# A change to a kernel

A Trainium2 kernel in raw Bass for eight cores. Each change is traced through the code before it is run; then its result is given, and at the end why.

## The inputs

From the reference program:

~~~python
kernel_name = 'mk_seq_postln_d1_jaxref_1024_54949a'
def setup_inputs(seed: int = 0):
    np.random.seed(seed)
    _w = jnp.asarray
    def _L0_attn_setup():
        import jax, jax.numpy as jnp
        import numpy as np
        DT = 1.0
        N_HEAD = 16
        key = jax.random.key(seed)
        ks = jax.random.split(key, 10)
        B, T, D = (2, 2048, 1024)
        s = 1.0 / np.sqrt(D)
        return {'x': jax.random.normal(ks[0], (B, T, D), dtype=jnp.float32), 'Wq': jax.random.uniform(ks[1], (D, D), jnp.float32, -s, s), 'bq': jnp.zeros((D,), jnp.float32), 'Wk': jax.random.uniform(ks[2], (D, D), jnp.float32, -s, s), 'bk': jnp.zeros((D,), jnp.float32), 'Wv': jax.random.uniform(ks[3], (D, D), jnp.float32, -s, s), 'bv': jnp.zeros((D,), jnp.float32), 'Wo': jax.random.uniform(ks[4], (D, D), jnp.float32, -s, s), 'bo': jnp.zeros((D,), jnp.float32), 'alpha': jnp.float32(0.01)}
    _L0_attn_in = _L0_attn_setup()
    def _L0_ffn_setup():
        import jax, jax.numpy as jnp
        import numpy as np
        BLOCK = 16
        _GRID = jnp.array([0.0, 0.5, 1.0, 1.5, 2.0, 3.0, 4.0, 6.0], dtype=jnp.float32)
        _MID = jnp.array([0.25, 0.75, 1.25, 1.75, 2.5, 3.5, 5.0], dtype=jnp.float32)
        def fp4_quant_dequant(x):
            shape = x.shape
            xb = x.reshape(shape[:-1] + (shape[-1] // BLOCK, BLOCK))
            scale = jnp.max(jnp.abs(xb), axis=-1, keepdims=True) / 6.0
            scale = jnp.maximum(scale, jnp.float32(1e-12))
            xn = xb / scale
            idx = jnp.searchsorted(_MID, jnp.abs(xn))
            q = _GRID[idx] * jnp.sign(xn) * scale
            return q.reshape(shape)
        def fp4_linear(x, w):
            xq = fp4_quant_dequant(x)
            wq = fp4_quant_dequant(w)
            return jnp.einsum('bsk,nk->bsn', xq, wq)
        key = jax.random.key(seed)
        k1, k2, k3, k4 = jax.random.split(key, 4)
        H, I = (1024, 2816)
        x = jax.random.normal(k1, (4, 4096, H), dtype=jnp.float32)
        w_gate = jax.random.normal(k2, (I, H), dtype=jnp.float32) * 0.02
        w_up = jax.random.normal(k3, (I, H), dtype=jnp.float32) * 0.02
        w_down = jax.random.normal(k4, (H, I), dtype=jnp.float32) * 0.02
        return {'x': x, 'w_gate': w_gate, 'w_up': w_up, 'w_down': w_down}
    _L0_ffn_in = _L0_ffn_setup()
    _d = {
        "L0_attn_x": _L0_attn_in["x"],
        "L0_attn_Wq": _L0_attn_in["Wq"],
        "L0_attn_bq": _L0_attn_in["bq"],
        "L0_attn_Wk": _L0_attn_in["Wk"],
        "L0_attn_bk": _L0_attn_in["bk"],
        "L0_attn_Wv": _L0_attn_in["Wv"],
        "L0_attn_bv": _L0_attn_in["bv"],
        "L0_attn_Wo": _L0_attn_in["Wo"],
        "L0_attn_bo": _L0_attn_in["bo"],
        "L0_attn_alpha": _L0_attn_in["alpha"],
        "L0_ffn_w_gate": _L0_ffn_in["w_gate"],
        "L0_ffn_w_up": _L0_ffn_in["w_up"],
        "L0_ffn_w_down": _L0_ffn_in["w_down"],
    }
    _x0 = _d["L0_attn_x"]
    _d["L0_attn_x"] = jax.random.normal(jax.random.fold_in(jax.random.key(seed), 1), (8, 2048, 1024), dtype=_x0.dtype)
    del _x0
    return _d
~~~

## The kernel

This version passes the check below. Parts that the changes do not touch are left out, as marked.

~~~python
import numpy as np
import concourse.bass as bass
import concourse.mybir as mybir
from concourse.bass_utils import run_bass_kernel_spmd
from contextlib import ExitStack
F32 = mybir.dt.float32
BF16 = mybir.dt.bfloat16
U16 = mybir.dt.uint16
AF = mybir.ActivationFunctionType
ALU = mybir.AluOpType
AX = mybir.AxisListType
T = 2048
D = 1024
NP = 8
NTT = T // 128
NCT = D // 128
QC = 512
NQC = T // QC
I_FF = 2816
HF = I_FF // 2
NIT = I_FF // 128
# ... lines 22 to 30 left out
class Tok:
    def __init__(self, sem, at, seq):
        self.sem = sem
        self.at = at
        self.seq = seq
        self.val = None
class Prog:
# ... lines 38 to 41 left out
        self.seq = 0
    def op(self, eng, at, fn, waits=(), sem=None, k=1, signal=True):
        self.seq += 1
        if sem is None and signal:
            sem = self.own[eng]
        tok = Tok(sem, at, self.seq) if sem is not None else None
        waits = [t for t in waits if t is not None]
        for t in waits:
            assert (t.at, t.seq) < (at, self.seq), (eng, t.at, at)
        self.ops[eng].append((at, self.seq, fn, waits, sem, k, tok))
        return tok
    def finish(self):
        for eng in self.ENGS:
            self.ops[eng].sort(key=lambda o: (o[0], o[1]))
            for (_, _, _, _, sem, k, tok) in self.ops[eng]:
                if sem is not None:
                    sem.n += k
                    tok.val = sem.n
    def emit(self, eng, e):
        done = {}
        for (_, _, fn, waits, sem, k, _) in self.ops[eng]:
            need = {}
            for t in waits:
                if t.val > need.get(t.sem, (0,))[0]:
                    need[t.sem] = (t.val, t.sem.h)
# ... lines 67 to 71 left out
            if sem is not None:
                i.then_inc(sem.h, k)
def build_program():
# ... lines 75 to 90 left out
    out_h = dram("out", [T, D], F32, "ExternalOutput")
    x1_d = dram("x1_scr", [T, D], F32, "Internal")
    x1q_d = dram("x1q_scr", [T, D], BF16, "Internal")
    hq_d = dram("hq_scr", [T, I_FF], BF16, "Internal")
    wgs_d = dram("wg_scr", [NIT, 128, D], BF16, "Internal")
    wus_d = dram("wu_scr", [NIT, 128, D], BF16, "Internal")
# ... lines 97 to 99 left out
    with es:
        for e, n in (("tensor", "sT"), ("vector", "sV"), ("scalar", "sA"), ("gpsimd", "sG")):
            p.own[e] = Sem(nc, es, n)
        sem = lambda n: Sem(nc, es, n)
        sems = lambda n, k: [Sem(nc, es, f"{n}{i}") for i in range(k)]
        BASE = 16384
        KB = 1024
        def sb(name, cols, dt, off):
            size = cols * (4 if dt == F32 else 2)
            assert off % 32 == 0 and BASE + off + size <= 229344, (name, off, size)
            return nc.alloc_sbuf_tensor_at(name, [128, cols], dt, offset=BASE + off).ap()
        O_C = 0
# ... lines 112 to 126 stand in the diff
        bvb = sb("bvb", D, F32, O_C + 5 * KB)
        tab = sb("tab", 1944, F32, O_C + 9 * KB)
        xT = sb("xTs", NCT * T, BF16, O_X).rearrange("p (q c t) -> p q c t", q=NQC, t=QC)
        attnT = sb("attnT", NP * T, BF16, O_AT).rearrange("p (c t) -> p c t", t=T)
# ... lines 131 to 149 stand in the diff
        qr = sb("qr", 88, F32, O_QZ + 22528)
        qs = sb("qs", 88, F32, O_QZ + 22880)
        ring = [sb(f"ring{i}", D, F32, O_X + 4 * KB * i) for i in range(4)]
        wo = sb("wos", NCT * D, BF16, O_X + 16 * KB).rearrange("p (c d) -> p c d", d=D)
        wdT = sb("wdT", NIT * D, BF16, O_X + 20 * KB).rearrange(
            "p (q i d) -> p q i d", i=NIT, d=128)
        wgT = sb("wgT", NIT * D, BF16, O_R1).rearrange("p (n c i) -> p n c i", c=NCT, i=128)
        wuT = sb("wuT", NIT * D, BF16, O_R1 + 44 * KB).rearrange(
            "p (n c i) -> p n c i", c=NCT, i=128)
        O_Z = O_R1 + 88 * KB
        hb = [sb(f"hb{i}", HF, F32, O_Z + 5632 * i) for i in range(3)]
        hq = [sb(f"hq{i}", HF, BF16, O_Z + 16896 + 2816 * i) for i in range(2)]
        hqT = [sb(f"hqT{i}", I_FF, BF16, O_Z + 22528 + 5632 * i).rearrange(
# ... lines 163 to 170 stand in the diff
        fr = sb("fr", 88, F32, O_C + 15 * KB)
# ... lines 172 to 179 stand in the diff
        TE, DV, AC, PO, SP = "tensor", "vector", "scalar", "gpsimd", "sync"
        op = p.op
        def quant_chain(src, xn, o, F, r, s):
            nb = F // 16
# ... lines 184 to 186 left out
            hi = xn.bitcast(U16)[:, 1::2]
            u = o.bitcast(U16)
            k = F / 1024.0
            return [
                (1.22 * k, lambda e: e.tensor_reduce(
                    out=r, in_=blk(src), axis=AX.X, op=ALU.max, apply_absolute_value=True)),
                (0.22, lambda e: e.tensor_scalar(
                    out=s, in0=r, scalar1=S_MUL, scalar2=S_MIN, op0=ALU.mult, op1=ALU.max)),
                (0.56 * k, lambda e: e.reciprocal(out=r, in_=s)),
                (1.23 * k, lambda e: e.scalar_tensor_tensor(
                    out=blk(xn), in0=blk(src), scalar=X_MUL, in1=bc(r),
                    op0=ALU.mult, op1=ALU.mult)),
                (0.69 * k, lambda e: e.tensor_scalar(
                    out=u, in0=hi, scalar1=32.0, scalar2=None, op0=ALU.add)),
# ... lines 201 to 206 left out
        d_x = sems("dX", 4)
        d_w = sems("dW", 2)
        d_v = sem("dWV")
        t_x, t_w, t_v = {}, {}, {}
        def load_x(c, a):
            t_x[c] = op(PO, a, lambda e: e.dma_start(
                out=xT[:, c], in_=xT_h[c].rearrange("p (c t) -> p c t", t=QC)),
                sem=d_x[c], k=16)
        def load_qk(hp, a, free):
            s = hp % 2
            for w, h in ((0, wq_h), (1, wk_h)):
                t_w[hp] = op(PO, a, lambda e, w=w, h=h: e.dma_start(
                    out=wqk[s][w], in_=h[hp].rearrange("p (c m) -> p c m", m=128)),
                    [free], sem=d_w[s], k=16)
        def load_v(g, a, free):
            t_v[g] = op(PO, a, lambda e: e.dma_start(
# ... lines 223 to 228 left out
        load_x(2, -100)
        load_x(3, -99)
        load_qk(1, -98, None)
        d_c = sem("dC")
# ... lines 233 to 240 stand in the diff
        for r0 in (0, 32):
            t_o = op(SP, -96, lambda e, r0=r0: e.dma_start(
                out=bof[r0:r0 + 1, :], in_=bo_h), [t_x[0]], sem=d_o, k=16)
        iota = lambda c0, pat, base, cm: op(
            PO, -97, lambda e: e.iota(out=tab[:, c0[0]:c0[1]], pattern=pat, base=base,
                                      channel_multiplier=cm,
                                      allow_small_or_imprecise_dtypes=True))
        iota((0, 896), [[1, 896]], -384, -1)
        iota((896, 1408), [[1, 512]], 0, 0)
        iota((1408, 1920), [[-1, 512]], 511, 0)
# ... lines 251 to 257 stand in the diff
        t1 = op(DV, -95.5, lambda e: e.tensor_scalar(
            out=aneg, in0=aneg, scalar1=-1.0, scalar2=None, op0=ALU.mult), [t_c])
        t2 = op(DV, -95.5, lambda e: e.scalar_tensor_tensor(
            out=tab, in0=tab, scalar=-1.0, in1=tab, op0=ALU.mult, op1=ALU.max), [t_i])
        t3 = op(AC, -95, lambda e: e.activation(
            out=tab, in_=tab, func=AF.Exp, scale=aneg[:, 0:1]), [t1, t2])
        t_tab = op(DV, -94, lambda e: e.tensor_scalar(
            out=tab[:, 896:1920], in0=tab[:, 896:1920], scalar1=0.125, scalar2=None,
            op0=ALU.mult), [t3])
        toep = tab[:, 0:896]
        strB = tab[:, 896:1408]
# ... lines 269 to 281 stand in the diff
        W0 = 2.6
        def at(u, j):
            x = 16 * u + j
            if x < 0:
                return x
            return x * W0 if x < 16 else 16 * W0 + (x - 16)
# ... lines 288 to 316 stand in the diff
        pfree = [([], -1e9), ([], -1e9)]
# ... lines 318 to 323 stand in the diff
        av_last = {}
        sd_exp = [None, None]
        sd_n = [0]
        sd_list, exp_put = [], set()
        def put_proj(job, keys):
            kind, a_, b_ = job
# ... lines 330 to 332 left out
            pt = sc_ps[2][:, bank * 512:(bank + 1) * 512]
            if kind == "V":
                g, tt = a_, b_
                need = [t_x[tt // 4], t_v[g]]
            else:
                hp, c = a_, b_
                need = [t_x[c], t_w[hp]]
            tok = None
            kk = fa + 0.02
            for i in range(NCT):
                kk = max(kk, keys[i])
                if kind == "V":
                    fn = lambda e, i=i: e.matmul(
                        out=pt, lhsT=xT[:, tt // 4, i, (tt % 4) * 128:(tt % 4 + 1) * 128],
                        rhs=wvs[:, i, :], start=(i == 0), stop=(i == NCT - 1))
                else:
                    w = wqk[hp % 2][0 if kind == "Q" else 1]
                    fn = lambda e, i=i, w=w: e.matmul(
                        out=pt, lhsT=w[:, i, :], rhs=xT[:, c, i, :],
                        start=(i == 0), stop=(i == NCT - 1))
                last = i == NCT - 1
                tok = op(TE, kk, fn, ft + need if i == 0 else [], signal=last)
# ... lines 355 to 385 stand in the diff
            proj_last["all"] = tok
            if kind == "Q" and c == 3 and hp + 2 < NP:
# ... lines 388 to 427 stand in the diff
                f = op(DV, km, lambda e: e.tensor_tensor(
# ... lines 429 to 435 stand in the diff
                s_tok[(u, j)] = (f, SD[n], n, km, None)
            else:
                s_tok[(u, j)] = (tok, pt, None, k0, buf)
                free_at[buf] = 1e9
        pt_n = [0]
        pt_free = [None] * PTR
        evac = {}
        norm = {}
        ex_last = [-50.0]
        av_at = [-50.0]
        def put_exp(u, j):
            hp, qc = units[u]
            kt = tiles[u][j]
            exp_put.add((u, j))
            tok, src, n, a0, buf = s_tok[(u, j)]
            k0 = max(ex_last[0] + 0.02, at(u, j) + 1.0, a0 + 0.05)
            ri = pt_n[0] % PTR
            pt_n[0] += 1
            if pt_free[ri] is not None:
                k0 = max(k0, pt_free[ri].at + 0.02)
            ex_last[0] = k0
            if n is not None:
                scl = 1.0
            elif kt < 4 * qc:
                m = 4 * qc - kt
                scl = sclB[:, m - 1:m]
            else:
                m = kt - 4 * qc - 4
                scl = sclA[:, m:m + 1]
            f = op(AC, k0, lambda e: e.activation(
                out=PT[ri], in_=src, func=AF.Exp, scale=scl), [tok, pt_free[ri], t_tab])
            if n is not None:
                sd_exp[n] = f
            else:
# ... lines 470 to 508 stand in the diff
        xi = 0
        def drain(cond):
            nonlocal xi
# ... lines 512 to 549 stand in the diff
        wg_r = wg_h.rearrange("(n q) c -> n q c", q=128)
        wu_r = wu_h.rearrange("(n q) c -> n q c", q=128)
        wd_r = wd_h.rearrange("(n q) i -> n q i", q=128)
        chunks = []
        for n in range(NIT):
            chunks.append((wg_r[n], wgs_d[n], D))
            chunks.append((wu_r[n], wus_d[n], D))
        for n in range(8):
            for h in range(2):
                chunks.append((wd_r[n, :, h * HF:(h + 1) * HF],
                               wds_d[n, :, h * HF:(h + 1) * HF], HF))
        d_wl = sems("dWL", 2)
        d_wt = sems("dWT", 2)
        d_ws = sems("dWS", 2)
# ... lines 564 to 570 stand in the diff
            f *= room
            for x, y in spans:
                if f <= y - x:
                    return x + f
                f -= y - x
            return spans[-1][1]
# ... lines 577 to 581 left out
        def w_load(k, a):
            src, _, F = chunks[k]
            loads[k] = op(SP, a, lambda e: e.dma_start(out=wst[k % 2][:, 0:F], in_=src),
                          [w_read.get(k - 2), t_x[2] if k < 2 else None],
                          sem=d_wl[k % 2], k=16)
        w_load(0, at(0, 3))
        w_load(1, at(0, 3.1))
        prev = None
        for k, (src, dst, F) in enumerate(chunks):
# ... lines 591 to 593 left out
            for n, (dur, fn) in enumerate(quant_chain(x, x, o, F, qr, qs)):
                need = [prev]
# ... lines 596 to 607 left out
            w_tr[k] = op(SP, cur + 0.1, lambda e, t3=t3, o=o: e.dma_start_transpose(
                out=t3, in_=o), [prev, w_st.get(k - 2)], sem=d_wt[s], k=16)
            w_st[k] = op(SP, cur + 5.0, lambda e, dst=dst, s=s, F=F: e.dma_start(
                out=dst, in_=wtr[s][:, 0:F]), [w_tr[k]], sem=d_ws[s], k=16)
# ... lines 612 to 617 left out
        gate = t_attn + [prev] + t_ws + [av_last[NP - 1]] + list(free_tok[0]) + list(free_tok[1])
        started = set()
        def fop(eng, a, fn, waits=(), sem=None, k=1, signal=True):
            waits = list(waits)
            if eng not in started:
                started.add(eng)
                waits += gate
# ... lines 625 to 631 stand in the diff
        d_wu = sems("dWU", 6)
        t_wg, t_wu = {}, {}
        wgs_r = wgs_d.rearrange("n p x -> p n x")
# ... lines 635 to 647 stand in the diff
        x_r = x_h.rearrange("(t p) d -> t p d", p=128)
        x1_r = x1_d.rearrange("(t p) d -> t p d", p=128)
        out_r = out_h.rearrange("(t p) d -> t p d", p=128)
        dve = [X0]
        queue = []
        fchain = [prev]
        class Chain:
            def __init__(self, ready, ops, done):
                self.ready = ready
                self.ops = ops
                self.toks = []
                self.done = done
                self.end = None
            def step(self):
                dur, fn, extra = self.ops[len(self.toks)]
                a = max(dve[0], self.ready)
                tk = fop(DV, a, fn, [self.toks[-1] if self.toks else fchain[0]] + extra())
                fchain[0] = tk
                self.toks.append(tk)
# ... lines 667 to 678 left out
        def urgent(t, dur, fn, waits):
            fill(t)
            a = max([t, dve[0]] + [w.at + 0.001 for w in waits if w is not None])
            tk = fop(DV, a, fn, waits)
# ... lines 683 to 689 left out
        def layer_norm(x, t, tk):
            st = 8 * (ln_n[0] % 8)
            ln_n[0] += 1
            c = lambda i: stat[:, st + i:st + i + 1]
            a1 = fop(AC, t, lambda e: e.activation(
                out=junk, in_=x, func=AF.Identity, accum_out=c(0)), [tk, junk_tok[0]])
            a2 = fop(AC, t + 0.01, lambda e: e.activation(
# ... lines 697 to 699 left out
            ts = lambda o, i, m, b_: (lambda e: e.tensor_scalar(
                out=c(o), in0=c(i), scalar1=m, scalar2=b_, op0=ALU.mult, op1=ALU.add))
            tt = lambda o, i, j, f: (lambda e: e.tensor_tensor(
                out=c(o), in0=c(i), in1=j, op=f))
            g1 = fop(PO, t, ts(2, 0, -1.0 / D, 0.0), [a2])
            g2 = fop(PO, t, ts(3, 1, 1.0 / D, EPS), [g1])
            g3 = fop(PO, t, tt(4, 2, c(2), ALU.mult), [g2])
            g4 = fop(PO, t, tt(5, 3, c(4), ALU.subtract), [g3])
            g5 = fop(PO, t, tt(6, 5, nhalf, ALU.pow), [g4])
            g6 = fop(PO, t, tt(7, 2, c(6), ALU.mult), [g5])
            n = fop(AC, t + 2.4, lambda e: e.activation(
                out=x, in_=x, func=AF.Identity, scale=c(6), bias=c(7)), [g6])
            return n, t + 3.7
# ... lines 713 to 734 stand in the diff
            ya = ps_y[y]
            need = [t_wo, y_free[y][0], norm[NU - 4 + tt // 4], t_bo]
            for c in range(2):
                fop(TE, t0, lambda e, c=c: e.matmul(
                    out=ya[:, c * 512:(c + 1) * 512], lhsT=one33[0:33, :],
                    rhs=bo33[0:33, c * 512:(c + 1) * 512], start=True, stop=False),
                    need if c == 0 else [], signal=False)
            for i in range(NCT):
                for c in range(2):
                    last = i == NCT - 1 and c == 1
                    tk = fop(TE, t0, lambda e, i=i, c=c: e.matmul(
                        out=ya[:, c * 512:(c + 1) * 512],
                        lhsT=attnT[:, i, tt * 128:(tt + 1) * 128],
                        rhs=wo[:, i, c * 512:(c + 1) * 512],
                        start=False, stop=(i == NCT - 1)), [], signal=last)
            pe[0] = t0 + 18 * SLOT
            w_last[0] = tk
            rt, t = urgent(pe[0] + 0.05, 1.25, lambda e: e.tensor_tensor(
                out=row, in0=ya, in1=row, op=ALU.add), [tk, ld])
            y_free[y] = (rt, t)
            nt, t = layer_norm(row, t + 0.05, rt)
            sv = fop(PO, t + 0.1, lambda e: e.dma_start(out=x1_r[tt], in_=row),
                     [nt], sem=d_ws2[s], k=16)
            x1_st[tt] = (sv, t + 3.5)
            w_free[s] = sv
        ring_n = [0]
        ring_user = [None, None, None]
        def take_ring():
            s = ring_n[0] % 3
# ... lines 764 to 770 stand in the diff
            return s, old
        x1_chain = {}
        x1q_tr = {}
        xt_last = {}
        xt_at = {}
        def start_x1(tt, t):
            s, fr_ = take_ring()
            row = ring[1 + s]
            sv, ts = x1_st[tt]
            a = max(t, ts - 2.0, fr_.at + 0.01, sv.at + 0.01)
            ld = fop(SP, a, lambda e: e.dma_start(out=row, in_=x1_r[tt]),
                     [fr_, sv], sem=d_rl[s], k=16)
# ... lines 783 to 785 left out
            def done_(tok, t_):
                b_ = max([t_ + 0.05] + ([xt_last[tt - 2].at + 0.01] if tt >= 2 else []))
                x1q_tr[tt] = fop(SP, b_, lambda e: e.dma_start_transpose(
                    out=x1qT[q], in_=x1q[q]), [tok, xt_last.get(tt - 2)],
# ... lines 790 to 805 left out
        d_last = {}
        def segment(tt, ci, xt):
            n0, nn = SEG[ci]
# ... lines 809 to 811 left out
            F = nn * 128
            half = ci // 3
# ... lines 814 to 818 left out
            hs = (h_n[0] - 1) % 3
            t0 = pe[0]
            for k_, (wT, pst, tw) in enumerate(((wgT, ps_g, t_wg), (wuT, ps_u, t_wu))):
                for i in range(NCT):
                    need = []
                    if i == 0:
                        need = [xt, tw[ci], silu_tok.get(n_ - 2) if k_ == 0
                                else mul_tok.get(n_ - 2)]
                        t0 = max([t0] + [w.at + 0.001 for w in need if w is not None])
                    last = i == NCT - 1
                    tk = fop(TE, t0, lambda e, i=i, wT=wT, pst=pst: e.matmul(
                        out=pst[g][:, 0:F], lhsT=x1qT[tt % 2][:, i, :],
                        rhs=wT[:, n0:n0 + nn, i, :], start=(i == 0),
                        stop=(i == NCT - 1)), need, signal=last)
# ... lines 833 to 836 left out
            mo = mul_tok.get(n_ - 2)
            si = fop(AC, max(t0 - 8 * SLOT * F / 512 + 0.05, mo.at + 0.01 if mo else 0),
                     lambda e: e.activation(
# ... lines 840 to 846 stand in the diff
            mul_tok[n_] = mu
            if ci % 3 == 2:
# ... lines 849 to 855 stand in the diff
                        [tok, fr_], sem=d_ht[half][tt % 2], k=16)
                    hq_at[idx] = b_ + 8.0
                cc = quant_chain(hb[hs], hb[hs], hq[q], HF, fr, fs)
                ex = [lambda: [mu], lambda: [], lambda: [], lambda: [],
                      lambda: [hq_tr.get(idx - 2)], lambda: [], lambda: []]
                c = Chain(t, [(d, f, x) for (d, f), x in zip(cc, ex)], done_)
                queue.append(c)
                h_chain[hs] = c
# ... lines 864 to 875 left out
        def job_d(tt):
            force(hcs[2 * tt + 1], 7)
            pe[0] = max(pe[0], hq_at[2 * tt + 1])
            s, fr_ = take_ring()
            row = ring[1 + s]
            a = max(pe[0] - 6.0, fr_.at + 0.01)
            ld = fop(SP, a, lambda e: e.dma_start(out=row, in_=x1_r[tt]),
                     [fr_, x1_st[tt][0]], sem=d_rl[s], k=16)
# ... lines 884 to 887 left out
            for it in range(NIT):
                for c in range(2):
                    last = it == NIT - 1 and c == 1
                    tk = fop(TE, t0, lambda e, it=it, c=c: e.matmul(
# ... lines 892 to 895 left out
                        if it == 0 and c == 0 else [], signal=last)
            pe[0] = t0 + 44 * SLOT
            d_last[tt] = tk
            rt, t = urgent(pe[0] + 0.05, 1.25, lambda e: e.tensor_tensor(
                out=row, in0=ya, in1=row, op=ALU.add), [tk, ld])
            y_free[y] = (rt, t)
            nt, t = layer_norm(row, t + 0.05, rt)
            sv = fop(PO, t + 0.1, lambda e: e.dma_start(out=out_r[tt], in_=row),
# ... lines 904 to 916 stand in the diff
            if tt == 6:
                start_x1(1, pe[0])
        wd_s = wds_d.rearrange("q p x -> p q x")
        for h in range(2):
            t_wd.append(fop(SP, pe[0] + 0.2, lambda e, h=h: e.dma_start(
# ... lines 922 to 924 left out
        for tt in range(NTT + LAG):
            if tt < NTT:
                job_g(tt)
                if tt + 2 < NTT:
# ... lines 929 to 932 left out
        for r in sorted(out_last):
            op(SP, END, lambda e, r=r: e.wait_ge(d_rs[r].h, d_rs[r].n), [], signal=False)
        p.finish()
        with nc.Block() as block:
            @block.tensor
            def _(e):
                p.emit("tensor", e)
            @block.vector
            def _(e):
                p.emit("vector", e)
            @block.scalar
            def _(e):
                p.emit("scalar", e)
            @block.gpsimd
            def _(e):
                p.emit("gpsimd", e)
            @block.sync
            def _(e):
# ... lines 951 to 981 left out
~~~

## The check

Each version is built for the chip and then run in the instruction-level simulator with its race detector on. The run must end, and the outputs must be finite and agree with the reference within bounds. A version can fail by a data race, a semaphore race, a deadlock, NaN or inf, wrong values, a read of memory that it has not written, or a refusal by the build. The simulator fills memory that was never written with NaN and refuses most reads of bytes that still belong to an earlier tile.

## Change 1, to the kernel above

~~~diff
--- before.py
+++ after.py
@@ -112,15 +112,14 @@
         O_X = 17 * KB
         O_AT = O_X + 32 * KB
         O_R1 = O_AT + 32 * KB
-        O_R2 = O_R1 + 46 * KB
-        O_EV = O_R2 + 48 * KB
-        O_QZ = O_EV + 6 * KB
+        O_R2 = O_R1 + 44 * KB
+        O_EV = O_R2 + 55 * KB
+        O_QZ = O_EV + 4 * KB
         bqs = sb("bqs", NCT, F32, O_C)
         bq8 = sb("bq8", NCT, F32, O_C + 32)
         bks = sb("bks", NCT, F32, O_C + 64)
         aneg = sb("aneg", 1, F32, O_C + 96)
         nhalf = sb("nhalf", 1, F32, O_C + 128)
-        ones64 = sb("ones64", 64, BF16, O_C + 256)
         stat = sb("stat", 64, F32, O_C + 384)
         one33 = sb("one33", 128, BF16, O_C + 640)
         bo33 = sb("bo33", D, BF16, O_C + 1 * KB)
@@ -131,19 +130,17 @@
         wqk = [[sb(f"wqk{s}{w}", NCT * 128, BF16, O_R1 + (2 * s + w) * 2 * KB)
                 .rearrange("p (c m) -> p c m", m=128) for w in range(2)] for s in range(2)]
         wvs = sb("wvs", NCT * 512, BF16, O_R1 + 8 * KB).rearrange("p (c m) -> p c m", m=512)
-        VV = [sb("V0", NTT * 512, BF16, O_R1 + 16 * KB).rearrange("p (k d) -> p k d", d=512),
-              sb("V1", NTT * 512, BF16, O_R2).rearrange("p (k d) -> p k d", d=512)]
-        KT, Q0, QB, QA = [], [], [], []
-        for s, o in ((0, O_R1 + 32 * KB), (1, O_R2 + 16 * KB)):
-            KT.append(sb(f"KT{s}", T, BF16, o))
-            Q0.append(sb(f"Qd{s}", T, BF16, o + 4 * KB))
-            QB.append(sb(f"Qb{s}", 3 * QC, BF16, o + 8 * KB))
-            QA.append(sb(f"Qa{s}", 3 * QC, BF16, o + 11 * KB))
+        VW = NTT * 4 * 192
+        Vt = [sb("V0", VW, BF16, O_R1 + 16 * KB), sb("V1", VW, BF16, O_R2)]
+        VV = [v.rearrange("p (k n d) -> p k n d", n=4, d=192) for v in Vt]
+        KT = [sb("KT0", T, BF16, O_R1 + 40 * KB), sb("KT1", T, BF16, O_R2 + 24 * KB)]
+        QR = [[sb(f"Q{i}{n}", QC, BF16, O_R2 + (28 + 3 * i + n) * KB) for n in range(3)]
+              for i in range(3)]
         PTR = 5
-        PT = [sb(f"PT{i}", 2 * QC, BF16, O_R2 + (30 + 2 * i) * KB) for i in range(PTR)]
-        SD = [sb(f"SD{i}", 2 * QC, F32, O_R2 + (40 + 4 * i) * KB) for i in range(2)]
-        AVs = [sb(f"AVs{i}", QC, F32, O_EV + 2 * KB * i) for i in range(2)]
-        recD = sb("recD", QC, F32, O_EV + 4 * KB)
+        PT = [sb(f"PT{i}", 2 * QC, BF16, O_R2 + (37 + 2 * i) * KB) for i in range(PTR)]
+        SD = [sb(f"SD{i}", 2 * QC, F32, O_R2 + (47 + 4 * i) * KB) for i in range(2)]
+        AVs = [sb("AVs0", QC, F32, O_EV), sb("AVs1", QC, F32, O_C + 3 * KB)]
+        recD = sb("recD", QC, F32, O_EV + 2 * KB)
         wst = [sb(f"wst{i}", HF, F32, O_QZ + 5632 * i) for i in range(2)]
         wqo = [sb(f"wqo{i}", HF, BF16, O_QZ + 11264 + 2816 * i) for i in range(2)]
         wtr = [sb(f"wtr{i}", HF, BF16, O_QZ + 16896 + 2816 * i) for i in range(2)]
@@ -163,8 +160,9 @@
             "p (i t) -> p i t", t=128) for i in range(2)]
         x1qT = [sb(f"x1qT{i}", D, BF16, O_Z + 33792 + 2 * KB * i).rearrange(
             "p (c t) -> p c t", t=128) for i in range(2)]
-        wrow = [ring[0], hb[0][:, 0:D], hb[1][:, 0:D], hb[2][:, 0:D],
-                sb("wrow4", D, F32, O_Z + 22528), sb("wrow5", D, F32, O_Z + 28160)]
+        wrow = [hb[0][:, 0:D], hb[1][:, 0:D], hb[2][:, 0:D],
+                sb("wrow4", D, F32, O_Z + 22528), sb("wrow5", D, F32, O_Z + 28160)] + ring
+        W_SLOT = [5, 6, 7, 8] + [(0, 1, 2, 3, 4, 5)[k % 6] for k in range(NTT - 4)]
         sg = [sb(f"sg{i}", QC, F32, O_C + 5 * KB + 2 * KB * i) for i in range(2)]
         x1q = [sb(f"x1q{i}", D, BF16, O_C + 9 * KB + 2 * KB * i) for i in range(2)]
         junk = sb("junk", D, BF16, O_C + 13 * KB)
@@ -172,8 +170,7 @@
         fs = sb("fs", 88, F32, O_C + 15 * KB + 384)
         ps = es.enter_context(nc.psum_tensor("ps", [128, 4096], F32)).ap()
         sc_ps = [ps[:, 1024 * i:1024 * (i + 1)] for i in range(3)]
-        ps_av = ps[:, 3072:3584]
-        ps_d = ps[:, 3584:4096]
+        ps_ab = [ps[:, 3072:3584], ps[:, 3584:4096]]
         ps_y = [ps[:, 0:1024], ps[:, 1024:2048]]
         ps_g = [ps[:, 2048:2560], ps[:, 2560:3072]]
         ps_u = [ps[:, 3072:3584], ps[:, 3584:4096]]
@@ -233,8 +230,8 @@
         for dst, src in ((bqs, bq_h), (bks, bk_h), (aneg, al_h)):
             t_c = op(SP, -100, lambda e, dst=dst, src=src: e.dma_start(out=dst, in_=src),
                      sem=d_c, k=16)
-        bof = sb("bof", D, F32, O_R2 + 16 * KB)
-        boh = sb("boh", D, F32, O_R2 + 20 * KB)
+        bof = sb("bof", D, F32, O_R2 + 47 * KB)
+        boh = sb("boh", D, F32, O_R2 + 51 * KB)
         d_b = sem("dB")
         t_b = op(SP, -96, lambda e: e.dma_start(out=bvb, in_=bv_h), [t_x[0]], sem=d_b, k=16)
         d_o = sem("dO")
@@ -251,7 +248,9 @@
         iota((1920, 1932), [[128, 12]], 128, -1)
         op(PO, -97, lambda e: e.memset(nhalf, -0.5))
         t_i = iota((1932, 1944), [[128, 12]], 1, 1)
-        op(DV, -95.5, lambda e: e.memset(ones64, 1.0))
+        for v in VV:
+            for k in range(NTT):
+                t_one = op(DV, -95.5, lambda e, v=v, k=k: e.memset(v[:, k, :, 64:128], 1.0))
         op(DV, -95.5, lambda e: e.memset(one33, 1.0))
         op(DV, -95.5, lambda e: e.tensor_scalar(
             out=bq8, in0=bqs, scalar1=0.125, scalar2=None, op0=ALU.mult), [t_c])
@@ -269,13 +268,13 @@
         strA = tab[:, 1408:1920]
         sclB = tab[:, 1920:1932]
         sclA = tab[:, 1932:1944]
-        b0 = op(DV, 1.0, lambda e: e.memset(bo33[0:64, :], 0.0))
-        b1 = op(DV, 1.01, lambda e: e.tensor_copy(out=bo33[0:1, :], in_=bof[0:1, :]),
+        b0 = op(DV, -94.0, lambda e: e.memset(bo33[0:64, :], 0.0))
+        b1 = op(DV, -93.8, lambda e: e.tensor_copy(out=bo33[0:1, :], in_=bof[0:1, :]),
                 [b0, t_o])
-        b2 = op(DV, 1.02, lambda e: e.tensor_copy(out=bo33[32:33, :], in_=bof[32:33, :]),
+        b2 = op(DV, -93.7, lambda e: e.tensor_copy(out=bo33[32:33, :], in_=bof[32:33, :]),
                 [b1])
-        b3 = op(DV, 1.03, lambda e: e.tensor_copy(out=boh[32:33, :], in_=bo33[32:33, :]), [b2])
-        t_bo = op(DV, 1.04, lambda e: e.tensor_tensor(
+        b3 = op(DV, -93.6, lambda e: e.tensor_copy(out=boh[32:33, :], in_=bo33[32:33, :]), [b2])
+        t_bo = op(DV, -93.5, lambda e: e.tensor_tensor(
             out=bo33[32:33, :], in0=bof[32:33, :], in1=boh[32:33, :], op=ALU.subtract), [b3])
         units = [(hp, qc) for hp in range(NP) for qc in range(NQC)]
         NU = len(units)
@@ -288,29 +287,24 @@
         tiles = {}
         for u, (hp, qc) in enumerate(units):
             di = [4 * qc + i for i in range(4)]
-            tiles[u] = di + [k for k in range(NTT) if k not in di]
-        def hp_jobs(hp):
-            return [("Q", hp, 0), ("K", hp, 0), ("K", hp, 1), ("K", hp, 2), ("K", hp, 3),
-                    ("Q", hp, 1), ("Q", hp, 2), ("Q", hp, 3)]
-        V0 = lambda t: ("V", 0, t)
+            nd = [k for k in range(NTT) if k not in di]
+            tiles[u] = [k for i in range(4) for k in nd[3 * i:3 * i + 3] + [di[i]]]
+        V0 = [("V", 0, t) for t in tiles[0]]
         jobs = {u: [] for u in range(NU)}
-        jobs[0] = [("K", 0, 1), V0(0), V0(1), V0(2), V0(3), ("K", 0, 2), V0(4), V0(5), V0(6),
-                   V0(7), ("K", 0, 3), V0(8), V0(9), ("Q", 0, 1), V0(10), V0(11), V0(12),
-                   V0(13), V0(14), V0(15)]
-        j1 = hp_jobs(1)
-        jobs[1] = [("Q", 0, 2)] + j1[0:2]
-        jobs[2] = [("Q", 0, 3)] + j1[2:5]
-        jobs[3] = j1[5:8]
+        jobs[0] = ([("K", 0, 1)] + V0[0:3] + [("K", 0, 2)] + V0[3:8] + [("K", 0, 3)] + V0[8:11]
+                   + [("Q", 0, 1)] + V0[11:16])
+        jobs[1] = [("Q", 0, 2), ("Q", 0, 3), ("K", 1, 0)]
+        jobs[2] = [("Q", 1, 0), ("K", 1, 1)]
+        jobs[3] = [("Q", 1, 1), ("K", 1, 2), ("K", 1, 3)]
         vj = [("V", 1, t) for t in range(NTT)]
-        for hp in range(2, 8):
-            jj = hp_jobs(hp)
-            for i in range(4):
-                u = 4 * (hp - 1) + i
-                jobs[u] = jj[2 * i:2 * i + 2]
-                if u < 16:
-                    n = 2 if u % 3 == 0 else 1
-                    jobs[u] = jobs[u] + vj[:n]
-                    vj = vj[n:]
+        for u in range(4, NU - 2):
+            jobs[u] = [("Q", (u + 2) // 4, (u + 2) % 4)]
+            if u // 4 + 1 < NP:
+                jobs[u].append(("K", u // 4 + 1, u % 4))
+            if u < 16:
+                n = 2 if u % 3 == 0 else 1
+                jobs[u] += vj[:n]
+                vj = vj[n:]
         assert not vj
         free_tok = [[], [], []]
         free_at = [-1e9, -1e9, -1e9]
@@ -318,6 +312,7 @@
         pbank = [0]
         last_at = [-90.0]
         q_tok, k_tok, v_tok = {}, {}, {}
+        q_last = {}
         proj_last = {}
         s_tok = {}
         slot_last = {}
@@ -355,31 +350,32 @@
             ke = kk + 0.1
             if kind == "V":
                 f = op(DV, ke, lambda e: e.tensor_tensor(
-                    out=VV[g][:, tt, :], in0=pt, in1=bvb[:, g * 512:(g + 1) * 512],
+                    out=VV[g][:, tt].rearrange("p n (h d) -> p n h d", d=64)[:, :, 0::2, :],
+                    in0=pt.rearrange("p (n h d) -> p n h d", n=4, h=2),
+                    in1=bvb[:, g * 512:(g + 1) * 512].rearrange("p (n h d) -> p n h d", n=4, h=2),
                     op=ALU.add), [tok, t_b])
                 v_tok[(g, tt)] = f
             elif kind == "K":
                 f = op(DV, ke, lambda e: e.tensor_scalar(
                     out=KT[hp % 2][:, c * 512:(c + 1) * 512], in0=pt,
                     scalar1=bks[:, hp:hp + 1], scalar2=None, op0=ALU.add),
-                    [tok, t_c, slot_last.get(hp - 2), t_bo if hp == 1 else None])
+                    [tok, t_c, slot_last.get(hp - 2)])
                 k_tok[(hp, c)] = f
             else:
                 ke += 0.6
+                qs_ = QR[(4 * hp + c) % 3]
+                old = q_last.get(4 * hp + c - 3)
                 f = op(AC, ke, lambda e: e.activation(
-                    out=Q0[hp % 2][:, c * 512:(c + 1) * 512], in_=pt, func=AF.Identity,
-                    bias=bq8[:, hp:hp + 1], scale=0.125),
-                    [tok, t_tab, slot_last.get(hp - 2), t_bo if hp == 1 else None])
-                q_tok[(hp, c, "d")] = f
-                for nm, ok, dst, st, cc in (("b", c > 0, QB, strB, c - 1),
-                                            ("a", c < 3, QA, strA, c)):
+                    out=qs_[0], in_=pt, func=AF.Identity,
+                    bias=bq8[:, hp:hp + 1], scale=0.125), [tok, t_tab, old])
+                q_tok[(hp, c, 0)] = f
+                for n, ok, st in ((1, c > 0, strB), (2, c < 3, strA)):
                     if ok:
                         ke += 0.05
-                        f = op(DV, ke, lambda e, dst=dst, st=st, cc=cc: e.scalar_tensor_tensor(
-                            out=dst[hp % 2][:, cc * 512:(cc + 1) * 512], in0=pt,
-                            scalar=bqs[:, hp:hp + 1], in1=st, op0=ALU.add, op1=ALU.mult),
-                            [f, slot_last.get(hp - 2)])
-                        q_tok[(hp, c, nm)] = f
+                        f = op(DV, ke, lambda e, n=n, st=st: e.scalar_tensor_tensor(
+                            out=qs_[n], in0=pt, scalar=bqs[:, hp:hp + 1], in1=st,
+                            op0=ALU.add, op1=ALU.mult), [f, old])
+                        q_tok[(hp, c, n)] = f
             pfree[bank] = ([f], ke)
             free_tok[2] = pfree[0][0] + pfree[1][0]
             free_at[2] = max(pfree[0][1], pfree[1][1])
@@ -388,40 +384,34 @@
                 load_qk(hp + 2, ke + 0.1, tok)
             if kind == "V" and g == 0 and tt == NTT - 1:
                 load_v(1, ke + 0.1, tok)
-        def put_score(u, j):
+        def put_score(u, j, nominal):
             hp, qc = units[u]
             kt = tiles[u][j]
-            diag = j < 4
-            buf = (2, 0, 1, 2)[j] if diag else j % 2
-            nominal = at(u, j) - 1.0
-            if j == 0 and u > 0:
-                nominal = at(u, -2) - 1.15
-            k0 = max(last_at[0] + 0.02, nominal, free_at[buf] + 0.02)
-            last_at[0] = k0
+            diag = j % 4 == 3
+            buf = 2 if diag else (j - j // 4) % 2
+            k0 = max(last_at[0] + 0.01, nominal, free_at[buf] + 0.02)
             sl = hp % 2
-            if diag:
-                Qs, q0, nm = Q0[sl], qc * 512, "d"
-            elif kt < 4 * qc:
-                Qs, q0, nm = QB[sl], (qc - 1) * 512, "b"
-            else:
-                Qs, q0, nm = QA[sl], qc * 512, "a"
-            need = free_tok[buf] + [q_tok[(hp, qc, nm)], k_tok[(hp, kt // 4)]]
+            n = 0 if diag else (1 if kt < 4 * qc else 2)
+            Qs = QR[u % 3][n]
+            need = free_tok[buf] + [q_tok[(hp, qc, n)], k_tok[(hp, kt // 4)]]
             k0 = max([k0] + [t.at + 0.02 for t in need])
-            last_at[0] = k0
+            if not diag:
+                last_at[0] = k0
             pt = sc_ps[buf]
             for half in range(2):
                 r0 = 64 * half
                 tok = op(TE, k0, lambda e, r0=r0, half=half: e.matmul(
                     out=pt[:, half * 512:(half + 1) * 512],
                     lhsT=KT[sl][r0:r0 + 64, kt * 128:(kt + 1) * 128],
-                    rhs=Qs[r0:r0 + 64, q0:q0 + 512], start=True, stop=True,
+                    rhs=Qs[r0:r0 + 64, :], start=True, stop=True,
                     tile_position=(r0, 0)), need if half == 0 else [], signal=half == 1)
             slot_last[hp] = tok
+            q_last[u] = tok
             if diag:
                 n = sd_n[0] % 2
                 sd_n[0] += 1
                 sd_list.append((u, j))
-                x0 = 384 - 128 * j
+                x0 = 384 - 128 * (j // 4)
                 km = k0 + 0.1
                 if sd_exp[n] is not None:
                     km = max(km, sd_exp[n].at + 0.02)
@@ -429,7 +419,7 @@
                     out=SD[n].rearrange("p (h q) -> p h q", h=2),
                     in0=pt.rearrange("p (h q) -> p h q", h=2),
                     in1=toep[:, x0:x0 + 512].unsqueeze(1).broadcast_to([128, 2, 512]),
-                    op=ALU.mult), [tok, t_tab, sd_exp[n]])
+                    op=ALU.mult), [tok, t_tab, sd_exp[n], t_bo if u == 0 else None])
                 free_tok[buf], free_at[buf] = [f], km
                 if buf == 2:
                     pfree[0] = pfree[1] = ([f], km)
@@ -470,39 +460,42 @@
                 free_tok[buf], free_at[buf] = [f], k0
             g = hp // 4
             first, last = j == 0, j == NTT - 1
-            need = [f, v_tok[(g, kt)]]
-            if first:
-                need += evac.get(u - 1, [])
-            ka = max([k0 + 0.6, av_at[0] + 0.02] + [t.at + 0.02 for t in need])
+            need = [f, v_tok[(g, kt)], t_one if u == 0 and first else None]
+            ka = max([k0 + (1.2 if first else 0.6), av_at[0] + 0.02]
+                     + [t.at + 0.02 for t in need if t is not None])
+            for half in range(2):
+                if first and u > 0:
+                    need = need + evac[u - 1][half]
+                    ka = max([ka] + [t.at + 0.02 for t in evac[u - 1][half]])
+                tok = op(TE, ka, lambda e, half=half: e.matmul(
+                    out=ps_ab[half], lhsT=VV[g][:, kt, hp % 4, 64 * half:64 * half + 128],
+                    rhs=PT[ri][:, half * 512:(half + 1) * 512], start=first, stop=last),
+                    need, signal=half == 1 or last)
+                need = []
+                if last:
+                    av_half[half] = tok
             av_at[0] = ka
-            for half in range(2):
-                r0 = 64 * half
-                d0 = (hp % 4) * 128 + half * 64
-                op(TE, ka, lambda e, half=half, r0=r0, d0=d0: e.matmul(
-                    out=ps_av[r0:r0 + 64, :], lhsT=VV[g][:, kt, d0:d0 + 64],
-                    rhs=PT[ri][:, half * 512:(half + 1) * 512], start=first, stop=last,
-                    skip_group_check=True, tile_position=(0, r0)),
-                    need if half == 0 else [], signal=False)
-            for half in range(2):
-                r0 = 64 * half
-                tok = op(TE, ka, lambda e, half=half, r0=r0: e.matmul(
-                    out=ps_d[r0:r0 + 64, :], lhsT=ones64,
-                    rhs=PT[ri][:, half * 512:(half + 1) * 512], start=first, stop=last,
-                    skip_group_check=True, tile_position=(0, r0)), [], signal=half == 1)
             pt_free[ri] = tok
             av_last[hp] = tok
             if last:
                 s = u % 2
-                cp = op(DV, ka + 0.1, lambda e: e.tensor_copy(out=AVs[s], in_=ps_av),
-                        [tok, norm.get(u - 2)])
-                ln = op(AC, ka + 0.9, lambda e: e.activation(
-                    out=recD, in_=ps_d, func=AF.Ln), [tok, norm.get(u - 1)])
+                ev = []
+                for half in range(2):
+                    lo, hi = slice(64 * half, 64 * half + 64), slice(64 - 64 * half, 128 - 64 * half)
+                    cp = op(DV, ka + 0.1 + 0.01 * half, lambda e, half=half, lo=lo: e.tensor_copy(
+                        out=AVs[s][lo, :], in_=ps_ab[half][lo, :]),
+                        [av_half[half], norm.get(u - 2)])
+                    ln = op(AC, ka + 0.9 + 0.01 * half, lambda e, half=half, lo=lo, hi=hi:
+                            e.activation(out=recD[lo, :], in_=ps_ab[half][hi, :], func=AF.Ln),
+                            [av_half[half], norm.get(u - 1)])
+                    ev.append([cp, ln])
                 rc = op(AC, ka + 1.9, lambda e: e.activation(
                     out=recD, in_=recD, func=AF.Exp, scale=-1.0), [ln])
-                evac[u] = [cp, ln]
+                evac[u] = ev
                 norm[u] = op(PO, ka + 2.0, lambda e: e.tensor_tensor(
                     out=attnT[:, hp, qc * QC:(qc + 1) * QC], in0=AVs[s], in1=recD,
                     op=ALU.mult), [cp, rc])
+        av_half = [None, None]
         put_proj(("Q", 0, 0), [-9.0] * 8)
         put_proj(("K", 0, 0), [-8.0] * 8)
         exps = [(u, j) for u in range(NU) for j in range(NTT)]
@@ -512,38 +505,36 @@
             while cond():
                 put_exp(*exps[xi])
                 xi += 1
-        seq = [("S", 0, 0)]
+        seq = []
         for u in range(NU):
+            sc = W0 if u == 0 else 1.0
+            for j in range(NTT):
+                if j % 4 == 3:
+                    a_ = at(u, j - 3) - 0.5 * sc
+                else:
+                    a_ = at(u, j) - 0.98
+                seq.append((a_, "S", u, j))
             n = len(jobs[u])
-            if u == 0:
-                spots = [(int(i * 16 / n), [at(0, i * 16 / n) - 0.7 + 0.01 * m
-                                            for m in range(8)]) for i in range(n)]
-            else:
-                where = [3 + (i * 10) // (8 * n) for i in range(8 * n)]
-                spots = [(where[8 * i], [at(u, w) - 0.7 for w in where[8 * i:8 * i + 8]])
-                         for i in range(n)]
-            pj = list(zip(spots, jobs[u]))
-            for j in range(1, NTT):
-                while pj and pj[0][0][0] < j:
-                    (_, keys), job = pj.pop(0)
-                    seq.append(("P", job, keys))
-                if j == 14 and u > 0 and u + 1 < NU:
-                    seq.append(("S", u + 1, 0))
-                seq.append(("S", u, j))
-            for (_, keys), job in pj:
-                seq.append(("P", job, keys))
-            if u == 0:
-                seq.append(("S", 1, 0))
-        for kind, a_, b_ in seq:
+            for i, job in enumerate(jobs[u]):
+                if u == 0:
+                    a_ = at(0, i * 16 / n) - 1.5
+                    keys = [a_ + 0.01 * m for m in range(8)]
+                else:
+                    b_ = at(u, 4 * (i * 4 // n) + 1) + 0.3
+                    keys = [b_, b_, b_ + 1, b_ + 1, b_ + 1, b_ + 2, b_ + 2, b_ + 2]
+                seq.append((keys[0], "P", job, keys))
+        seq.sort(key=lambda t: t[0])
+        for nominal, kind, a_, b_ in seq:
             if kind == "P":
                 put_proj(a_, b_)
+                continue
+            j = b_
+            if j % 4 == 3:
+                if sd_n[0] >= 2:
+                    drain(lambda: sd_list[sd_n[0] - 2] not in exp_put)
             else:
-                j = b_
-                buf = (2, 0, 1, 2)[j] if j < 4 else j % 2
-                drain(lambda: free_at[buf] > 1e8)
-                if j < 4 and sd_n[0] >= 2:
-                    drain(lambda: sd_list[sd_n[0] - 2] not in exp_put)
-                put_score(a_, j)
+                drain(lambda: free_at[(j - j // 4) % 2] > 1e8)
+            put_score(a_, j, nominal)
         drain(lambda: xi < len(exps))
         A_END = ex_last[0] + 4.0
         t_attn = [norm[u] for u in range(NU - 4, NU)]
@@ -564,7 +555,7 @@
         total = sum(sum(d for d, _ in quant_chain(wst[0][:, 0:F], wst[0][:, 0:F],
                                                   wqo[0][:, 0:F], F, qr, qs))
                     for _, _, F in chunks)
-        spans = [(at(0, 5), at(0, 15.5))] + [(at(u, 2.4), at(u, 15.9)) for u in range(1, NU)]
+        spans = [(at(0, 5), at(0, 16))] + [(at(u, 1.9), at(u, 16.4)) for u in range(1, NU)]
         spans[-1] = (spans[-1][0], at(NU - 1, 6))
         room = sum(y - x for x, y in spans)
         def place(f):
@@ -625,7 +616,7 @@
             return op(eng, a, fn, waits, sem=sem, k=k, signal=signal)
         d_wo = sem("dWO")
         t_pj = proj_last["all"]
-        t_wo = op(PO, at(28, 4), lambda e: e.dma_start(
+        t_wo = op(PO, at(30, 1), lambda e: e.dma_start(
             out=wo, in_=wo_h.rearrange("p (c d) -> p c d", d=D)), [t_pj], sem=d_wo, k=16)
         SEG = [(0, 4), (4, 4), (8, 3), (11, 4), (15, 4), (19, 3)]
         d_wg = sems("dWG", 6)
@@ -635,13 +626,13 @@
         wus_r = wus_d.rearrange("n p x -> p n x")
         flat = lambda a: a.rearrange("p n c i -> p n (c i)")
         for c, (n0, nn) in enumerate(SEG):
-            t_wg[c] = op(SP, at(28, 8) + c, lambda e, n0=n0, nn=nn: e.dma_start(
+            t_wg[c] = op(SP, at(30, 1) + c, lambda e, n0=n0, nn=nn: e.dma_start(
                 out=flat(wgT[:, n0:n0 + nn]), in_=wgs_r[:, n0:n0 + nn, :]),
                 [t_pj, slot_last[6], av_last[3]] + t_wgu, sem=d_wg[c], k=16)
         d_rl = sems("dRL", 4)
         d_rs = sems("dRS", 4)
-        d_wl2 = sems("dYL", 6)
-        d_ws2 = sems("dYS", 6)
+        d_wl2 = sems("dYL", 9)
+        d_ws2 = sems("dYS", 9)
         d_xt = sems("dXT", 2)
         d_ht = [sems("dHTa", 2), sems("dHTb", 2)]
         d_wdl = sems("dWDL", 2)
@@ -713,22 +704,21 @@
         y_free = [(None, 0.0), (None, 0.0)]
         y_n = [0]
         pe = [X0]
-        w_free = {i: None for i in range(6)}
-        w_alias = {i: [] for i in range(6)}
+        w_free = {i: None for i in range(9)}
         x1_st = {}
         w_last = [None]
         def job_w(tt):
-            s = tt % 6
+            s = W_SLOT[tt]
             row = wrow[s]
-            if s == 0 and tt < 6:
-                a = at(29, 0)
+            if tt < 4:
+                a = at(30, 1)
                 ld = op(SP, a, lambda e: e.dma_start(out=row, in_=x_r[tt]),
                         [t_pj], sem=d_wl2[s], k=16)
             else:
                 a = max(X0 - 8.0, pe[0] - 12.0,
                         w_free[s].at + 0.01 if w_free[s] else 0.0)
                 ld = fop(SP, a, lambda e: e.dma_start(out=row, in_=x_r[tt]),
-                         [w_free[s]] if tt >= 6 else gate, sem=d_wl2[s], k=16)
+                         [w_free[s]] if w_free[s] else gate, sem=d_wl2[s], k=16)
             y = y_n[0] % 2
             y_n[0] += 1
             t0 = max(pe[0], y_free[y][1] + 0.01, a + 0.1)
@@ -764,7 +754,7 @@
             ring_n[0] += 1
             old = ring_user[s]
             if old is None:
-                return s, t_pj
+                return s, w_free[6 + s]
             if isinstance(old, Chain):
                 force(old, 5)
                 return s, old.toks[4]
@@ -840,7 +830,7 @@
                 out=sg[g][:, 0:F], in_=ps_g[g][:, 0:F], func=AF.Silu), [tg, mo])
             silu_tok[n_] = si
             ch_ = h_chain[hs]
-            old = ch_.toks[4] if ch_ is not None else w_free[1 + hs]
+            old = ch_.toks[4] if ch_ is not None else w_free[hs]
             mu, t = urgent(t0 + 0.05, 0.68 * F / 512, lambda e: e.tensor_tensor(
                 out=hb[hs][:, c0:c0 + F], in0=sg[g][:, 0:F], in1=ps_u[g][:, 0:F],
                 op=ALU.mult), [tk, si, old])
@@ -849,7 +839,7 @@
                 idx = 2 * tt + half
                 q = idx % 2
                 def done_(tok, t_):
-                    fr_ = d_last.get(tt - 2, w_free[4 + tt % 2] if tt < 2 else None)
+                    fr_ = d_last.get(tt - 2, w_free[3 + tt % 2] if tt < 2 else None)
                     b_ = max(t_ + 0.05, fr_.at + 0.01)
                     hq_tr[idx] = fop(SP, b_, lambda e: e.dma_start_transpose(
                         out=hqT[tt % 2][:, 11 * half:11 * half + 11, :], in_=hq[q]),
@@ -904,13 +894,13 @@
                      [nt], sem=d_rs[s], k=16)
             ring_user[s] = sv
             out_last[s] = sv
-        job_w(0)
-        started.add(SP)
+        for tt in range(4):
+            job_w(tt)
         for c, (n0, nn) in enumerate(SEG):
             t_wu[c] = op(SP, X0 - 7.0 + 0.1 * c, lambda e, n0=n0, nn=nn: e.dma_start(
                 out=flat(wuT[:, n0:n0 + nn]), in_=wus_r[:, n0:n0 + nn, :]),
                 gate, sem=d_wu[c], k=16)
-        for tt in range(1, NTT):
+        for tt in range(4, NTT):
             job_w(tt)
             if tt == 4:
                 start_x1(0, pe[0])
~~~

### Trace

1. The hunks, in order.
 - Layout: O_R2, O_EV and O_QZ move; `ones64` goes.
 - V becomes 192 wide per head pair; Q becomes the 3-slot ring `QR`; PT, SD, AVs and recD move.
 - `wrow` gets 9 slots plus `W_SLOT`. `ps_av`/`ps_d` become `ps_ab`.
 - bof/boh move under SD. Memsets write ones into V. The bo33 chain moves to -94.
 - `tiles` puts a diagonal tile at every fourth place; `V0`, `jobs` and `q_last` change.
 - V, K and Q evacuation, scores, AV and normalisation change; `seq` is sorted by time.
 - Later hunks retime the wo, wg and x loads, and renumber `w_free`.

2. Space. O_QZ = 17+32+32+44+55+4 = 184 KB = 188416 bytes. The last buffer, `qs`, ends at 188416+22880+352 = 211648. Adding BASE 16384 gives 228032, under 229344. V0 takes R1+16..40 KB and KT0 takes 40..44. In R2, V1 takes 0..24, KT1 24..28, QR 28..37, PT 37..47, SD 47..55. AVs1 at O_C+3..5 KB lies between bo33 (1..3 KB) and bvb (5 KB). No overlap.

3. V layout. The evacuation takes h indices 0 and 2 of three 64-column groups, and the memset fills 64:128. Half 0 reads columns 0:128 (head, ones); half 1 reads 64:192 (ones, head). Every column is written: `t_one` is the last of 32 Vector memsets and the first AV matmul waits on it, and `v_tok` covers the V columns. The output has three free dimensions (4, 2, 64), which an operand can hold.

4. Can the two readers of one `ps_ab` bank collide? Half 0: Vector copies partitions 0-63 of bank 6 while Scalar reads 64-127 of it. Half 1 mirrors this in bank 7. The Trainium skill's PSUM page says that different quadrants of one bank run clean together. The next unit's first matmul in each bank waits on `evac[u - 1][half]`, holding both that half's copy and its Ln. The input/output partition shift gives recD the matching denominators. `rc` waits on the second Ln, whose value on the Scalar counter is above the first's.

5. QR reuse. Q of unit g goes to slot g%3 and waits on `q_last.get(g - 3)`. For u=4 the job is Q of unit 6, old unit 3, placed from at(4,1)+0.3, after unit 3's last scores (about at(3,14)-0.98). For u=1 the second job is Q(0,3), old unit 0, placed at at(1,5)+0.3. For u=29 it is unit 31, old unit 28. Each time the old unit's scores are already recorded, so the token is its final one.

6. K and SD. KT[hp%2] waits on `slot_last.get(hp - 2)`; those scores were all issued one head pair earlier. bof/boh now lie under SD[0] and SD[1]; both slots' first writes are in unit 0 and wait on `t_bo`.

7. Tile order of unit 0, by hand. di=[0,1,2,3], nd=[4..15]. `tiles[0]` = 4,5,6,0, 7,8,9,1, 10,11,12,2, 13,14,15,3. K(0,1) is keyed at -1.5, ahead of score j=0 at -0.98. K(0,2) at 6.82 precedes j=5 at 12.02. K(0,3) at 19.3 precedes j=10 at 25.0. The `v_tok` entries also exist when drained: score j=6 at 14.62 drains exp (0,3), whose V tile 0 was keyed at 8.9.

8. That same order feeds the projections: `V0 = [("V", 0, t) for t in tiles[0]]`, and `jobs[0]` ends with `V0[11:16]` = tiles 2, 13, 14, 15, 3. Does anything still assume that tile 15 is last? After evacuation `put_proj` has `if kind == "V" and g == 0 and tt == NTT - 1: load_v(1, ke + 0.1, tok)`. Before, V0(15) closed the list. Now tile 15 is job index 18 of 20 and tile 3 is index 19.

9. Following it through. Job 18 is keyed from 14.4*2.6-1.5 = 35.94; job 19 from 15.2*2.6-1.5 = 38.02. `load_v(1, ...)` is queued on the gpsimd queue soon after 35.94, with `tok` of tile 15 as its `free` token. The body's destination line is left out, but there is only one `wvs`, and V matmuls of both groups take `rhs=wvs[:, i, :]`, so group 1's weights must land there. Tile 3's eight matmuls, issued later on tensor, still read `wvs` for group 0.

10. Could another wait order them? Tile 3's need is `[t_x[0], t_v[0]]`, plus the bank's `pfree` token; `t_v[0]` is the earlier load, already met. Nothing makes the DMA wait for tile 3, as `free` names tile 15's last matmul. The gpsimd queue's neighbours do not help: unit 0's norm comes after exp (0,15), later than the load in queue order. TensorE queue order only puts tile 3 after tile 15, which is exactly the signal that releases the DMA. So a DMA write and TensorE reads of the same 8 KB per partition are unordered. If the DMA lands first, V tile 3 of heads 0-7 would use the wrong weights.

11. Does group 1 itself have trouble? V(1,t) waits on `t_v[1]`; that is sound.

12. Remaining places. wgT covers wqk, wvs, V0 and KT0, and waits on `t_pj`, `slot_last[6]` and `av_last[3]`. The early x rows (slots 5-8) use ring space inside xT chunks 0 and 1 and wait on `t_pj`. Slots 0-4 first wait on `gate`, and slot 5's reuse at tt=9 on `w_free[5]`. The aliases `w_free[6 + s]`, `w_free[hs]` and `w_free[3 + tt % 2]` match the renumbered list. Dropping `started.add(SP)` only adds gate waits.

13. Weighing. The one fault found is the early reload of `wvs`, unordered on every schedule, since no wait links tile 3's matmuls to it. It is met in unit 0. Wrong values would be its consequence, but the race detector should report the overlap first. The forecast is a data race on `wvs`.

Verdict before the run: it fails with a data race (chance of passing: 4 in 100).

### Result

The version failed with a data race.

~~~text
RaceCondition: Single-core race (core 0)
READ(wvs_59) without proper synchronization with prior op WRITE(wvs_59) that updates dWV to 32, but this READ only waited on dWV >= 16. The prior op is SDMA packets on SWDGE queue 0 (qPoolDynamic) engines 0,1,2,3,4,5,6,7,8,9,10,11,12,13,14,15 (#9 on engine 0).
Prior Instruction I-11194 :  PL DMACopy out=[dt.bfloat16@wvs_59_set:[[4096, 128], [1, 4096]]] in=[dt.float32@wv_set+524288:[[4096, 128], [1, 4096]]] queue=qPoolDynamic mode=Copy oob_is_err=True cce_op=AluOpType.bypass single_packet=False ant_dge_precooked=False  update:S[dWV]+=16
Current Instruction I-395 :  PE Matmult out=[dt.float32@ps_set+2560:[[4096, 128], [1, 512]]] in=[dt.bfloat16@wvs_59_set:[[4096, 128], [1, 512]], dt.bfloat16@xTs_53_set+384:[[16384, 128], [1, 128]]] start_tensor_calc=True stop_tensor_calc=False tile_size=(128, 128) tile_position=(0, 0) 
~~~

## Trying a fix

Steps 8 to 10 found this fault. The write is I-11194, group 1's load from `wv_set+524288`, raising dWV to 32. The read I-395, at `xTs_53_set+384`, is V tile 3 of group 0, which waited only for dWV >= 16. The reload must be released by tile 3, last in `tiles[0]`, instead of tile 15.

~~~diff
--- before.py
+++ after.py
@@ -383,5 +383,5 @@
             if kind == "Q" and c == 3 and hp + 2 < NP:
                 load_qk(hp + 2, ke + 0.1, tok)
-            if kind == "V" and g == 0 and tt == NTT - 1:
+            if kind == "V" and g == 0 and tt == tiles[0][-1]:
                 load_v(1, ke + 0.1, tok)
         def put_score(u, j, nominal):
~~~

The last matmul of tile 3 now releases the DMA, and TensorE issues it after every other group 0 projection, so no reader of the old weights remains. Group 1 starts in unit 4 and still finds `t_v[1]`. The similar `load_qk` after Q(hp, 3) stays sound: K(hp, 3) is queued in an earlier unit each time. No space or count changes. The remaining risk is a later fault in the ones-column layout, cross-partition Ln or FFN buffers. Chance of passing: 82 in 100.

The patched version passed the check.

The run confirms that the reload of `wvs` now comes after tile 3's matmuls and that nothing behind the first race fails the check; the patched version was not run on a chip. The patch cures the fault. It gives up only the part of the reload's lead that was unsafe, and change 1's new job order stays.

## Why change 1 failed

The rule comes from the Trainium skill's overview: engines run independently unless a semaphore orders them. A reload of a single buffer therefore has to be ordered after the last reader of its old contents. Before the change, V0(15) ended `jobs[0]`, so the condition on `NTT - 1` named that reader. A chip would be harmed too: the DMA may replace weights under tile 3's matmuls and give wrong V values (not run).

The trace in hindsight. The forecast was right. Steps 8 to 10 decided it: a condition on `NTT - 1` against a job order that ends 15, 3, and no wait joining the load to tile 3. Step 9 rested on a left-out line for the load's destination, inferred from the single `wvs`; the message confirms that destination. The patched version passed with only that condition changed.

To carry over. When a change reorders a list of jobs, check each condition that marks the last job by a fixed index, above all one that releases a shared buffer for a reload: in the new order it must name the last reader of the old contents, or a job ordered after it.
